# Start-up and window scheduling: six PSUM banks for the first maxima, projections before router logits, fewer zero-fill DMAs, a shorter three-part split and three more window steps

A Trainium2 kernel in raw Bass, reviewed for correctness before it was run.

## The reference

~~~python
import numpy as np
import jax
import jax.numpy as jnp
def _softmax(x, axis=-1):
    return jax.nn.softmax(x, axis=axis)
def _gelu(x):
    return jax.nn.gelu(x, approximate=True)
def _silu(x):
    return jax.nn.silu(x)
def _sigmoid(x):
    return jax.nn.sigmoid(x)
def _layernorm(x, axis=-1, eps=1e-05):
    m = jnp.mean(x, axis=axis, keepdims=True)
    v = jnp.var(x, axis=axis, keepdims=True)
    return (x - m) / jnp.sqrt(v + eps)
def _scatter_add(tgt, idx, src, axis=0):
    return tgt.at[idx].add(src)
def _segment_sum(src, seg, n):
    return jax.ops.segment_sum(src, seg, n)
kernel_name = 'mk_recurrent_d1_jaxref_r8_478c8e'
def setup_inputs(seed: int=0):
    np.random.seed(seed)
    _w = jnp.asarray
    def _L0_attn_setup():
        import math
        import jax, jax.numpy as jnp
        import numpy as np
        NUM_BUCKETS = 32
        MAX_DISTANCE = 128
        HEADS = 16
        D_MODEL = 128
        SEQ = 128
        BATCH = 4
        SCALE = (D_MODEL // HEADS) ** (-0.5)
        def _rel_pos_bucket_causal(seq_len):
            pos = jnp.arange(seq_len)
            n = jnp.maximum(pos[:, None] - pos[None, :], 0)
            max_exact = NUM_BUCKETS // 2
            val_large = max_exact + (jnp.log(jnp.maximum(n, 1).astype(jnp.float32) / max_exact) / math.log(MAX_DISTANCE / max_exact) * (NUM_BUCKETS - max_exact)).astype(jnp.int32)
            val_large = jnp.minimum(val_large, NUM_BUCKETS - 1)
            return jnp.where(n < max_exact, n, val_large)
        key = jax.random.key(seed)
        ks = jax.random.split(key, 6)
        s = 0.02
        return {'x': jax.random.normal(ks[0], (BATCH, SEQ, D_MODEL), jnp.float32), 'Wq': jax.random.normal(ks[1], (D_MODEL, D_MODEL), jnp.float32) * s, 'bq': jnp.zeros((D_MODEL,), jnp.float32), 'Wk': jax.random.normal(ks[2], (D_MODEL, D_MODEL), jnp.float32) * s, 'bk': jnp.zeros((D_MODEL,), jnp.float32), 'Wv': jax.random.normal(ks[3], (D_MODEL, D_MODEL), jnp.float32) * s, 'bv': jnp.zeros((D_MODEL,), jnp.float32), 'Wo': jax.random.normal(ks[4], (D_MODEL, D_MODEL), jnp.float32) * s, 'bo': jnp.zeros((D_MODEL,), jnp.float32), 'rel_emb': jax.random.normal(ks[5], (NUM_BUCKETS, HEADS), jnp.float32) * s}
    _L0_attn_in = _L0_attn_setup()
    def _L0_ffn_setup():
        import jax, jax.numpy as jnp
        import numpy as np
        E, D, F = (16, 128, 256)
        B, N = (2, 256)
        LN_EPS = 1e-05
        key = jax.random.key(seed)
        ks = jax.random.split(key, 8)
        s = 0.02
        return {'x': jax.random.normal(ks[0], (B, N, D), dtype=jnp.float32), 'router_w': jax.random.normal(ks[1], (E, D), dtype=jnp.float32) * s, 'router_b': jnp.zeros((E,), dtype=jnp.float32), 'w1': jax.random.normal(ks[2], (E, F, D), dtype=jnp.float32) * s, 'w2': jax.random.normal(ks[3], (E, D, F), dtype=jnp.float32) * s, 'w3': jax.random.normal(ks[4], (E, F, D), dtype=jnp.float32) * s, 'ln_g': jnp.ones((E, D), dtype=jnp.float32), 'ln_b': jnp.zeros((E, D), dtype=jnp.float32)}
    _L0_ffn_in = _L0_ffn_setup()
    _d = {'L0_attn_x': _L0_attn_in['x'], 'L0_attn_Wq': _L0_attn_in['Wq'], 'L0_attn_bq': _L0_attn_in['bq'], 'L0_attn_Wk': _L0_attn_in['Wk'], 'L0_attn_bk': _L0_attn_in['bk'], 'L0_attn_Wv': _L0_attn_in['Wv'], 'L0_attn_bv': _L0_attn_in['bv'], 'L0_attn_Wo': _L0_attn_in['Wo'], 'L0_attn_bo': _L0_attn_in['bo'], 'L0_attn_rel_emb': _L0_attn_in['rel_emb'], 'L0_ffn_router_w': _L0_ffn_in['router_w'], 'L0_ffn_router_b': _L0_ffn_in['router_b'], 'L0_ffn_w1': _L0_ffn_in['w1'], 'L0_ffn_w2': _L0_ffn_in['w2'], 'L0_ffn_w3': _L0_ffn_in['w3'], 'L0_ffn_ln_g': _L0_ffn_in['ln_g'], 'L0_ffn_ln_b': _L0_ffn_in['ln_b']}
    _x0 = _d['L0_attn_x']
    _d['L0_attn_x'] = jax.random.normal(jax.random.fold_in(jax.random.key(seed), 1), (1, 2048, 128), dtype=_x0.dtype)
    del _x0
    return _d
def reference(L0_attn_x, L0_attn_Wq, L0_attn_bq, L0_attn_Wk, L0_attn_bk, L0_attn_Wv, L0_attn_bv, L0_attn_Wo, L0_attn_bo, L0_attn_rel_emb, L0_ffn_router_w, L0_ffn_router_b, L0_ffn_w1, L0_ffn_w2, L0_ffn_w3, L0_ffn_ln_g, L0_ffn_ln_b):
    def _L0_attn_ref(x, Wq, bq, Wk, bk, Wv, bv, Wo, bo, rel_emb):
        import math
        import jax, jax.numpy as jnp
        import numpy as np
        NUM_BUCKETS = 32
        MAX_DISTANCE = 128
        HEADS = 16
        D_MODEL = 128
        SEQ = 128
        BATCH = 4
        SCALE = (D_MODEL // HEADS) ** (-0.5)
        def _rel_pos_bucket_causal(seq_len):
            pos = jnp.arange(seq_len)
            n = jnp.maximum(pos[:, None] - pos[None, :], 0)
            max_exact = NUM_BUCKETS // 2
            val_large = max_exact + (jnp.log(jnp.maximum(n, 1).astype(jnp.float32) / max_exact) / math.log(MAX_DISTANCE / max_exact) * (NUM_BUCKETS - max_exact)).astype(jnp.int32)
            val_large = jnp.minimum(val_large, NUM_BUCKETS - 1)
            return jnp.where(n < max_exact, n, val_large)
        b, n, d = x.shape
        h, hd = (HEADS, d // HEADS)
        q = (x @ Wq.T + bq).reshape(b, n, h, hd).transpose(0, 2, 1, 3)
        k = (x @ Wk.T + bk).reshape(b, n, h, hd).transpose(0, 2, 1, 3)
        v = (x @ Wv.T + bv).reshape(b, n, h, hd).transpose(0, 2, 1, 3)
        sim = jnp.einsum('bhid,bhjd->bhij', q, k)
        rp_bucket = _rel_pos_bucket_causal(n)
        bias = rel_emb[rp_bucket]
        sim = sim + jnp.transpose(bias, (2, 0, 1)) * SCALE
        i = jnp.arange(n)
        causal = jnp.where(i[None, :] > i[:, None], -jnp.inf, 0.0).astype(sim.dtype)
        sim = sim + causal
        attn = jax.nn.softmax(sim, axis=-1)
        out = jnp.einsum('bhij,bhjd->bhid', attn, v)
        out = out.transpose(0, 2, 1, 3).reshape(b, n, d)
        return out @ Wo.T + bo
    def _L0_ffn_ref(x, router_w, router_b, w1, w2, w3, ln_g, ln_b):
        import jax, jax.numpy as jnp
        import numpy as np
        E, D, F = (16, 128, 256)
        B, N = (2, 256)
        LN_EPS = 1e-05
        Bx, Nx, Dx = x.shape
        xf = x.reshape(-1, Dx)
        logits = xf @ router_w.T + router_b
        probs = jax.nn.softmax(logits, axis=-1)
        top_w, top_e = jax.lax.top_k(probs, 2)
        top_w = top_w / jnp.sum(top_w, axis=-1, keepdims=True)
        def body(acc, params):
            W1, W2, W3, gm, bt, eid = params
            h = jax.nn.silu(xf @ W1.T) * (xf @ W3.T)
            y = h @ W2.T
            mu = jnp.mean(y, axis=-1, keepdims=True)
            var = jnp.var(y, axis=-1, keepdims=True)
            yn = (y - mu) / jnp.sqrt(var + LN_EPS) * gm + bt
            coeff = jnp.sum(jnp.where(top_e == eid, top_w, 0.0), axis=-1)
            return (acc + coeff[:, None] * yn, None)
        eids = jnp.arange(router_w.shape[0], dtype=top_e.dtype)
        out, _ = jax.lax.scan(body, jnp.zeros_like(xf), (w1, w2, w3, ln_g, ln_b, eids))
        return out.reshape(Bx, Nx, Dx)
    x = L0_attn_x
    xn = _layernorm(x, axis=-1)
    s = _L0_attn_ref(xn, L0_attn_Wq, L0_attn_bq, L0_attn_Wk, L0_attn_bk, L0_attn_Wv, L0_attn_bv, L0_attn_Wo, L0_attn_bo, L0_attn_rel_emb)
    g = _silu(_L0_ffn_ref(xn, L0_ffn_router_w, L0_ffn_router_b, L0_ffn_w1, L0_ffn_w2, L0_ffn_w3, L0_ffn_ln_g, L0_ffn_ln_b))
    x = x + s * g
    return x
_drawn_inputs = setup_inputs
def setup_inputs(seed=0):
    import zlib
    import numpy as np
    out = dict(_drawn_inputs(seed))
    spreads = {'L0_attn_bq': (0.0, 0.8),
     'L0_attn_bk': (0.0, 2.0),
     'L0_attn_bv': (0.0, 0.8),
     'L0_attn_bo': (0.0, 0.1),
     'L0_ffn_router_b': (0.0, 0.29),
     'L0_ffn_ln_g': (1.0, 0.6),
     'L0_ffn_ln_b': (0.0, 0.8)}
    factors = {'L0_attn_Wq': 8.0,
     'L0_attn_Wk': 8.0,
     'L0_attn_Wv': 8.0,
     'L0_attn_Wo': 6.817,
     'L0_attn_rel_emb': 54.804}
    for name, (base, spread) in spreads.items():
        noise = np.random.default_rng([zlib.crc32(name.encode()), seed]).standard_normal(out[name].shape)
        drawn = base * np.exp(spread * noise) if base else spread * noise
        out[name] = jnp.asarray(drawn.astype(out[name].dtype))
    for name, factor in factors.items():
        out[name] = (out[name] * factor).astype(out[name].dtype)
    return out
~~~

## The kernel before

This version passed the check below.

Parts that the change does not touch are left out, as marked.

~~~python
from contextlib import ExitStack
import numpy as np
import concourse.bass as bass
from concourse import mybir
F32 = mybir.dt.float32
BF16 = mybir.dt.bfloat16
I32 = mybir.dt.int32
U32 = mybir.dt.uint32
ALU = mybir.AluOpType
ACT = mybir.ActivationFunctionType
AX = mybir.AxisListType
P = 128
N = 2048
D = 128
H = 16
HD = D // H
T = N // P
QC = 4
CH = QC * P
C = T // QC
GH = 4
G = H // GH
PARTS = 3
PROD = PARTS * PARTS * HD
ROWS = PROD + PARTS
BUCKETS = 32
MAX_DISTANCE = 128
SCALE = HD ** -0.5
SPAN = 3 * P
MASKED = -3.0e38
EPS = 1e-5
VW = 16
COLS = P // GH
SAFE_SUM = 1.0e30
E = 16
FF = 256
TOP = 2
SLOT_TILES = N * TOP // P + E - 1
LOOP_TILES = 48
NB = 4
WB = 8
AHEAD = WB - 2
MADE_TILES = LOOP_TILES + AHEAD
WROW = 2 * FF + FF + 2 * D
# ... lines 45 to 52 left out
STEPS = [(c, j) for c in range(C) for j in interleaved(c)]
FIRST_STEP = [min(u for u, (c, _) in enumerate(STEPS) if c == k) for k in range(C)]
LAST_STEP = [max(u for u, (c, _) in enumerate(STEPS) if c == k) for k in range(C)]
NS = len(STEPS)
PAIRS = GH // 2
BIASED = [(c, j) for c, j in STEPS if j >= QC * c - 1]
PRIME = 4
ST_BUFS = 3
P_BUFS = 2
# ... lines 62 to 87 left out
def build(nc, x, w_t, bqk, rows, rel, router_t, experts, hot, mask, ident, tri, iota, partition, ones, out):
    ctx = ExitStack()
    def sb(name, shape, dt=F32):
        return ctx.enter_context(nc.sbuf_tensor(name, shape, dt))
    def sem(name):
        return ctx.enter_context(nc.semaphore(name))
    parts_dram = nc.dram_tensor("parts_dram", [2, H, PARTS, HD, N], BF16).ap()
    shift_dram = nc.dram_tensor("shift_dram", [2, PARTS, GH * T, P], BF16).ap()
    bias_dram = nc.dram_tensor("bias_dram", [H, SPAN], F32).ap()
    slots_in = nc.dram_tensor("slots_in", [MADE_TILES * P, D], F32).ap()
    slots_out = nc.dram_tensor("slots_out", [LOOP_TILES * P, D], F32).ap()
    with ctx:
        w_sb = sb("w_sb", [D, 4, D])
        bqk_sb = sb("bqk_sb", [D, 2])
        row_sb = sb("row_sb", [1, 2 * D + E])
        rel_sb = sb("rel_sb", [BUCKETS, H])
        router_sb = sb("router_sb", [D, E])
        ident_sb = sb("ident_sb", [P, P])
        tri_sb = sb("tri_sb", [P, 2, P], BF16)
        iota_sb = sb("iota_sb", [P, 64])
        part_sb = sb("part_sb", [P, 1])
        one_row = sb("one_row", [1, P])
        zeros = sb("zeros", [P, 2 * D])
        xn = sb("xn", [P, T, D])
        attended = xn
        xnT = sb("xnT", [D, N])
        xnT_keys = sb("xnT_keys", [D, N])
        st6 = sb("st6", [P, T, 6])
        mv = sb("mv", [P, T, 2])
        rstd = sb("rstd", [P, T])
        var_eps = sb("var_eps", [P, T])
        neg_half = sb("neg_half", [P, T])
        bias_pm = sb("bias_pm", [P, H, 2 * P])
        aug = [sb(f"aug{b}", [P, 2, GH, N], BF16) for b in range(2)]
        v_all = sb("v_all", [P, T, D])
# ... lines 123 to 187 left out
        ps = ctx.enter_context(nc.psum_tensor("ps", [P, 8, CH], F32))
# ... lines 189 to 214 left out
        logits_in_psum = sem("logits_in_psum")
        top_ready = sem("top_ready")
        e2_ready = sem("e2_ready")
        routed_ready = sem("routed_ready")
        counts_in_psum = sem("counts_in_psum")
        slots_ready = sem("slots_ready")
        zeros_set = sem("zeros_set")
        slots_zeroed = sem("slots_zeroed")
        slots_filled = sem("slots_filled")
        v_ones_set = sem("v_ones_set")
        PRE_PROJ = 3 * C
        CONSTS = 7
        WEIGHTS = 4
        def attention_sems(tag):
            names = ("aug_in v_ready shift_ready shift_out shift_in scores_ready biased probs_ready "
                     "pv_done out_copied misc_ready misc_free out_done").split()
            return {n: sem(f"{tag}_{n}") for n in names}
        att = attention_sems("att")
        exact = attention_sems("exact")
        exact_done = sem("exact_done")
        exact_max_ready = sem("exact_max_ready")
        exact_max_free = sem("exact_max_free")
        largest_sum_ready = sem("largest_sum_ready")
        largest_sum_turned = sem("largest_sum_turned")
        redo_known = sem("redo_known")
# ... lines 240 to 253 left out
        y_stats_ready = sem("y_stats_ready")
        y_rstd_ready = sem("y_rstd_ready")
        slot_y_ready = sem("slot_y_ready")
        slot_y_out = [sem(f"slot_y_out{b}") for b in range(NB)]
        chosen_in = [sem(f"chosen_in{c}") for c in range(C)]
        mixed_ready = sem("mixed_ready")
        tanh_ready = sem("tanh_ready")
        result_ready = sem("result_ready")
        result_out = sem("result_out")
        MISC_G = T + 1 + C
        light = [u for u, (c, j) in enumerate(STEPS) if j < QC * c]
        out_turn = {min(u for u in light if u >= LAST_STEP[c] + 3): c for c in range(C - 1)}
        rest = [u for u in light if u not in out_turn and u >= FIRST_STEP[2] - 4]
        window_at = {u: t for t, u in enumerate(rest[:T])}
        shift_at = rest[T]
        def apart(engine):
            engine.sem_inc(passed, 1)
        def pe_window(s, b, tile, uses):
            nc.tensor.wait_ge(s["misc_free"], PRIME + uses)
            for h in range(GH):
                cols = slice(tile * P, (tile + 1) * P)
                last = nc.tensor.matmul(misc_ps[:, h * P:(h + 1) * P], aug[b][0:PROD, 0, h, cols],
                                        aug[b][0:PROD, 1, h, cols], start=True, stop=True)
            last.then_inc(s["misc_ready"], 1)
        def pe_shift(s, uses):
            nc.tensor.wait_ge(s["misc_free"], PRIME + uses)
            nc.tensor.wait_ge(s["shift_ready"], 1 + 2 * s["groups_shifted"])
            apart(nc.tensor)
            nc.tensor.transpose(misc_ps[0:GH * T, 0:P], neg_max[:, :], ident_sb[:, :]).then_inc(s["misc_ready"], 1)
        def pe_out_turn(s, q, c, uses):
            nc.tensor.wait_ge(s["out_copied"], PRIME + q + 1)
            nc.tensor.wait_ge(s["misc_free"], PRIME + uses)
            for t in range(QC):
                last = nc.tensor.transpose(misc_ps[:, t * P:(t + 1) * P], o_sb[c % 2][:, t * P:(t + 1) * P],
                                           ident_sb[:, :])
            last.then_inc(s["misc_ready"], 1)
        def pe_pv(s, g, b, u):
            c, j = STEPS[u]
# ... lines 292 to 297 left out
            for h in range(GH):
                last = nc.tensor.matmul(out_ps[h * COLS:h * COLS + VW, col:CH], v_aug[b][:, j, h, :],
                                        prob[u % P_BUFS][:, h, 0:n], start=(u in FIRST_STEP), stop=(u in LAST_STEP),
                                        skip_group_check=True)
            last.then_inc(s["pv_done"], 1)
        def pe_scores(s, g, b, u, pair):
            c, j = STEPS[u]
# ... lines 305 to 309 left out
            for i in range(2):
                h = 2 * pair + i
                nc.tensor.matmul(pair_ps[k % ST_BUFS][:, i, 0:n], aug[b][:, 1, h, j * P:(j + 1) * P],
                                 aug[b][:, 0, h, first * P:first * P + n],
                                 start=True, stop=True).then_inc(s["scores_ready"], 1)
        def pe_group(s, g, b, prepare):
            misc = s["misc_first"] + g * s["misc_group"]
# ... lines 317 to 342 left out
        def act_group(s, g, b):
            for u, (c, j) in enumerate(STEPS):
                n = (QC * (c + 1) - max(j, QC * c)) * P
                for pair in range(PAIRS):
                    k = PAIRS * u + pair
                    if (c, j) in BIASED:
                        nc.scalar.wait_ge(s["biased"], g * (GH * len(BIASED)) + GH * BIASED.index((c, j)) + 2 * (pair + 1))
                    else:
                        nc.scalar.wait_ge(s["scores_ready"], PRIME + g * (GH * NS) + 2 * (k + 1))
                    if pair == 0:
                        nc.scalar.wait_ge(s["pv_done"], PRIME + g * NS + u - P_BUFS + 1)
                    nc.scalar.activation(prob[u % P_BUFS][:, 2 * pair:2 * pair + 2, 0:n],
                                         pair_ps[k % ST_BUFS][:, :, 0:n], ACT.Exp).then_inc(s["probs_ready"], 1)
        def dve_window(s, steps, head, tile, uses):
            nc.vector.wait_ge(s["misc_ready"], uses + 1)
            steps.did(nc.vector.tensor_tensor(scored[:, :].rearrange("p (h k) -> p h k", h=GH),
                                              misc_ps[:, :].rearrange("p (h k) -> p h k", h=GH),
                                              bias_pm[:, bass.ds(head, GH), 0:P], ALU.add))
            steps.wait()
            nc.vector.reduce_max(row_max[:, :, tile:tile + 1], scored[:, :].rearrange("p (h k) -> p h k", h=GH),
                                 AX.X).then_inc(s["misc_free"], 1)
        def dve_shift(s, steps, uses):
            nc.vector.wait_ge(s["misc_free"], PRIME + uses)
            nc.vector.tensor_scalar(neg_max[:, :], row_max[:, :, :].rearrange("p h t -> p (h t)"), -1.0, None,
                                    ALU.mult).then_inc(s["shift_ready"], 1)
            nc.vector.wait_ge(s["misc_ready"], uses + 1)
            steps.did(nc.vector.tensor_copy(shift_f[:, :], misc_ps[0:GH * T, 0:P]))
            steps.wait()
            for a in range(PARTS):
# ... lines 372 to 379 left out
        def dve_out_copy(s, g, c):
            nc.vector.wait_ge(s["pv_done"], PRIME + g * NS + LAST_STEP[c] + 1)
            nc.vector.tensor_copy(o_sb[c % 2][:, :], out_ps[:, :]).then_inc(s["out_copied"], 1)
        def dve_out_norm(s, steps, head, c, uses):
            nc.vector.wait_ge(s["misc_ready"], uses + 1)
            view = misc_ps[:, :].rearrange("p (t h v) -> p t h v", t=QC, h=GH)
            tiles = slice(QC * c, QC * c + QC)
# ... lines 387 to 390 left out
            for t in range(QC):
                last = nc.vector.tensor_tensor(to[:, t], view[:, t, :, 0:HD],
                                               l_rcp[:, t, :].unsqueeze(2).to_broadcast([P, GH, HD]), ALU.mult)
            last.then_inc(s["misc_free"], 1)
        def dve_group(s, steps, g, head, next_head):
            prepare = next_head is not None
            misc = s["misc_first"] + g * s["misc_group"]
# ... lines 398 to 422 left out
        DVE_WINDOW = 1
        DVE_SHIFT = 1 + 2 * (PARTS - 1)
        DVE_GROUP = T * DVE_WINDOW + DVE_SHIFT + C
# ... lines 426 to 429 left out
        def sync_aug(s, b, head):
            first = head * HD * N
            for kp in range(PARTS):
                row = kp * PARTS * HD
                q_rows = bass.AP(parts_dram.tensor, PARTS * first, [[N, PARTS * HD], [PARTS * HD * N, GH], [1, N]])
                nc.sync.dma_start(aug[b][row:row + PARTS * HD, 0, :, :], q_rows).then_inc(s["aug_in"], 16)
                for qp in range(PARTS):
                    k_rows = bass.AP(parts_dram.tensor, PARTS * (P * N + first) + kp * HD * N,
# ... lines 438 to 446 left out
        AUG_DMAS = PARTS * (1 + PARTS)
        def next_head(n, half):
            return (2 * n + 1) * GH if half == 0 else 2 * GH
        MAX_UNITS = [(t, k) for t in range(T) for k in range(t // QC + 1)]
        def pe_maxima(s, g, b):
            nc.tensor.wait_ge(s["aug_in"], 16 * AUG_DMAS * (g + 1))
            nc.tensor.wait_ge(s["probs_ready"], PRIME + g * (PAIRS * NS))
            for v, (t, k) in enumerate(MAX_UNITS):
                n = (min(QC * (k + 1), t + 1) - QC * k) * P
                nc.tensor.wait_ge(exact_max_free, PRIME + g * len(MAX_UNITS) + v)
                for h in range(GH):
                    last = nc.tensor.matmul(ps[:, h, 0:n], aug[b][0:PROD, 0, h, t * P:(t + 1) * P],
                                            aug[b][0:PROD, 1, h, k * CH:k * CH + n], start=True, stop=True)
                last.then_inc(exact_max_ready, 1)
        def dve_maxima(steps, g, head):
            for v, (t, k) in enumerate(MAX_UNITS):
                tiles = range(QC * k, min(QC * (k + 1), t + 1))
# ... lines 464 to 476 left out
        DVE_MAXIMA = sum(tile >= t - 1 for t, k in MAX_UNITS for tile in range(QC * k, min(QC * (k + 1), t + 1))) + T
        att["misc_first"], att["misc_group"] = T + 1, MISC_G
        exact["misc_first"], exact["misc_group"] = 1, C + 1
        def redo_needed(engine):
            engine.wait_ge(redo_known, 1)
            return engine.value_load(redo[0:1, 0:1], min_val=0, max_val=1)
        def padding(b, side):
            return aug[b][P // 2:P, side, :, :].rearrange("p h n -> p (h n)").bitcast(F32)
        block = ctx.enter_context(nc.Block())
        @block.sync
        def _(sync):
            sync.dma_start(ident_sb[:, :], ident).then_inc(consts_in, 16)
            for c in range(C):
                tokens = x[c * CH:(c + 1) * CH, :].rearrange("(t p) d -> p t d", p=P)
                sync.dma_start(x_sb[:, QC * c:QC * (c + 1), :], tokens).then_inc(x_in[c], 16)
            sync.dma_start(w_sb[:, :, :], w_t).then_inc(weights_in, 16)
            sync.dma_start(bqk_sb[:, :], bqk).then_inc(weights_in, 16)
            sync.dma_start(row_sb[:, :], rows).then_inc(weights_in, 16)
            sync.dma_start(router_sb[:, :], router_t).then_inc(weights_in, 16)
            sync.wait_ge(zeros_set, 1)
            for s in range(0, MADE_TILES, 2):
                sync.dma_start(slots_in[s * P:(s + 2) * P, :].rearrange("(t p) d -> p t d", p=P),
                               zeros[:, :].rearrange("p (t d) -> p t d", t=2)).then_inc(slots_zeroed, 16)
            sync.wait_ge(bias_rows_ready, 1)
            sync.dma_start(bias_dram, bias_rows).then_inc(bias_rows_out, 16)
            sync.wait_ge(bias_rows_out, 16)
            sync.dma_start(bias_pm[:, :, :], bass.AP(bias_dram.tensor, 0, [[1, P], [SPAN, H], [1, 2 * P]])
                           ).then_inc(bias_in, 16)
            for side in range(2):
                for a in range(PARTS):
                    sync.wait_ge(parts_ready, side * PARTS + a + 1)
                    rows_a = bass.AP(parts_dram.tensor, (side * P * PARTS + a * HD) * N,
                                     [[PARTS * HD * N, H], [N, HD], [1, N]])
                    sync.dma_start(rows_a, qk_part[:, side, a, :]).then_inc(parts_out, 16)
            sync.wait_ge(padding_set, 3)
            for b in range(2):
                sync.dma_start(aug[b][PROD:ROWS, 1, :, :].rearrange("p h n -> p (h n)"), ones).then_inc(aug_ones_in, 16)
            sync.wait_ge(parts_out, 16 * 2 * PARTS)
            sync_aug(att, 0, 0)
            sync_shift(att, 0, 0)
            sync.wait_ge(padding_set, 4)
            with sync.Fori(0, G // 2) as n:
                for half in range(2):
                    g = 2 * n + half
                    sync.wait_ge(att["scores_ready"], PRIME + g * (GH * NS))
                    sync_aug(att, 1 - half, next_head(n, half))
                    sync_shift(att, 1 - half, g + 1)
            sync.wait_ge(att["aug_in"], 16 * AUG_DMAS * (G + 1))
            sync.wait_ge(att["shift_in"], 16 * (G + 1))
            with sync.If(redo_needed(sync)):
                with sync.Fori(0, G) as g:
# ... lines 528 to 534 left out
            for s in range(NB):
                sync.dma_start(slot_x[s], slots_in[s * P:(s + 1) * P, :]).then_inc(slot_x_in[s], 16)
            with sync.Fori(0, LOOP_TILES // WB) as n:
                for i in range(WB):
                    s = n * WB + i
                    b = i % NB
                    sync.wait_ge(slot_xT_in_psum, s + 1)
                    sync.dma_start(slot_x[b], slots_in[bass.ds((s + NB) * P, P), :]).then_inc(slot_x_in[b], 16)
                    sync.wait_ge(slot_y_ready, PRIME + s + 1)
                    sync.dma_start(slots_out[bass.ds(s * P, P), :], slot_y[b]).then_inc(slot_y_out[b], 16)
# ... lines 545 to 552 left out
        def _(pool):
            steps = Steps(nc.gpsimd, pool_done)
            nc.gpsimd.memset(zeros[:, :], 0.0).then_inc(zeros_set, 1)
            nc.gpsimd.memset(one_row[:, :], 1.0).then_inc(one_row_set, 1)
            steps.did(nc.gpsimd.memset(neg_half[:, :], -0.5))
            pool.wait_ge(stats_ready, T)
            steps.did(nc.gpsimd.tensor_scalar(var_eps[:, :], mv[:, :, 1], EPS, None, ALU.add))
            steps.wait()
            nc.gpsimd.tensor_tensor(rstd[:, :], var_eps[:, :], neg_half[:, :], ALU.pow).then_inc(rstd_ready, 1)
            pool.wait_ge(rstd_ready, 1)
            for b, side in ((0, 0), (0, 1), (1, 1)):
                nc.gpsimd.memset(padding(b, side), 0.0).then_inc(padding_set, 1)
            pool.wait_ge(padding_set, 3)
            nc.gpsimd.memset(v_aug[0][:, :, :, :], 1.0).then_inc(v_ones_set, 1)
            pool.wait_ge(proj_ready, PRE_PROJ)
            nc.gpsimd.memset(v_aug[1][:, :, :, :], 1.0).then_inc(v_ones_set, 1)
            pool.wait_ge(v_ones_set, 2)
            pool_v(att, 0, 0)
            pool.wait_ge(slots_zeroed, 16 * (MADE_TILES // 2))
            pool.wait_ge(slots_ready, 1)
            pool.wait_ge(att["v_ready"], 1)
            nc.gpsimd.memset(padding(1, 0), 0.0).then_inc(padding_set, 1)
            pool.wait_ge(padding_set, 4)
            for t in range(T):
                for k in range(TOP):
                    pool.indirect_dma_start(
                        out=slots_in[:, :], out_offset=bass.IndirectOffsetOnAxis(ap=slot_i[:, k, t:t + 1], axis=0),
                        in_=xn[:, t, :], in_offset=None).then_inc(slots_filled, 16)
            with pool.Fori(0, G // 2) as n:
                for half in range(2):
                    g = 2 * n + half
                    pool.wait_ge(att["pv_done"], PRIME + g * NS)
                    apart(pool)
                    pool_v(att, 1 - half, next_head(n, half))
            pool.wait_ge(att["v_ready"], G + 1)
            with pool.If(redo_needed(pool)):
                with pool.Fori(0, G) as g:
# ... lines 590 to 593 left out
            pool.wait_ge(attended_ready, C)
            pool.wait_ge(att["shift_in"], 16 * (G + 1))
            def fetch(s, b):
                nc.gpsimd.tensor_copy(wrow_now[:, b:b + 1], wrow_i[:, bass.ds(s, 1)]).then_inc(idx_ready, 1)
# ... lines 598 to 604 left out
            with pool.Fori(0, LOOP_TILES // WB) as n:
                for i in range(WB):
# ... lines 607 to 611 left out
                    apart(pool)
                    nc.gpsimd.tensor_scalar(y_eps[:, :], y_mv[:, i % 2, 1:2], EPS, None, ALU.add).then_inc(y_rstd_ready, 1)
                    pool.wait_ge(y_rstd_ready, 2 * s + 1)
                    apart(pool)
# ... lines 616 to 628 left out
                        out=chosen[k][:, t, :], out_offset=None, in_=slots_out[:, :],
                        in_offset=bass.IndirectOffsetOnAxis(ap=slot_i[:, k, t:t + 1], axis=0)
                        ).then_inc(chosen_in[t // QC], 16)
        @block.tensor
        def _(pe):
            pe.wait_ge(consts_in, 16 * CONSTS)
            for t in range(T):
                pe.wait_ge(xn_ready, t + 1)
                nc.tensor.transpose(ps[:, t // QC, (t % QC) * P:(t % QC + 1) * P], xn[:, t, :], ident_sb[:, :]
                                    ).then_inc(xT_in_psum, 1)
            nc.tensor.matmul(ps[0:H, 7, 0:SPAN], rel_sb[:, :], hot_sb, start=True, stop=True).then_inc(bias_in_psum, 1)
            pe.wait_ge(weights_in, 16 * WEIGHTS)
            pe.wait_ge(one_row_set, 1)
            for t in range(T):
                pe.wait_ge(xT_ready, t // QC + 1)
                nc.tensor.matmul(ps[:, 6, t * E:(t + 1) * E], xnT[:, t * P:(t + 1) * P], router_sb[:, :],
                                 start=True, stop=False)
                last = nc.tensor.matmul(ps[:, 6, t * E:(t + 1) * E], one_row[:, :], row_sb[:, 2 * D:2 * D + E],
                                        start=False, stop=True)
            last.then_inc(logits_in_psum, 1)
            for i in range(2 * C):
                c = i % C
                if i >= 2:
                    pe.wait_ge(proj_ready, i - 1)
                nc.tensor.matmul(ps[:, 4 + i % 2, :], w_sb[:, i // C, :], xnT[:, c * CH:(c + 1) * CH],
                                 start=True, stop=True).then_inc(proj_in_psum, 1)
            for c in range(C):
                i = 2 * C + c
                pe.wait_ge(proj_ready, i - 1)
                pe.wait_ge(xT_keys_ready, c + 1)
                for t in range(QC):
                    to = ps[:, 4 + i % 2, t * P:(t + 1) * P]
                    tok = (QC * c + t) * P
                    nc.tensor.matmul(to, xnT_keys[:, tok:tok + P], w_sb[:, 2, :], start=True, stop=False)
                    last = nc.tensor.matmul(to, one_row[:, :], row_sb[:, 0:D], start=False, stop=True)
                last.then_inc(proj_in_psum, 1)
            pe.wait_ge(routed_ready, 1)
            for k in range(2):
                last = nc.tensor.matmul(ps[:, 7, k * T * E:(k + 1) * T * E], tri_sb[:, k, :],
                                        is_routed[:, :, :].rearrange("p t e -> p (t e)"), start=True, stop=True)
            last.then_inc(counts_in_psum, 1)
            pe.wait_ge(slots_ready, 1)
            pe.wait_ge(proj_ready, PRE_PROJ)
            pe.wait_ge(aug_ones_in, 32)
            pe.wait_ge(att["aug_in"], 16 * AUG_DMAS)
            for t in range(T):
                pe_window(att, 0, t, t)
            att["groups_shifted"] = 0
            pe_shift(att, T)
            with pe.Fori(0, G // 2) as n:
                for half in range(2):
                    pe_group(att, 2 * n + half, half, True)
            pe.wait_ge(largest_sum_ready, 1)
            nc.tensor.transpose(misc_ps[0:1, 0:P], largest_sum[:, :], ident_sb[:, :]).then_inc(largest_sum_turned, 1)
            with pe.If(redo_needed(pe)):
                with pe.Fori(0, G) as g:
                    pe_maxima(exact, g, 0)
                    exact["groups_shifted"] = g
                    pe_shift(exact, g * exact["misc_group"])
                    pe_group(exact, g, 0, False)
                pe.wait_ge(exact["misc_free"], PRIME + G * exact["misc_group"])
            for t in range(T):
                last = nc.tensor.transpose(ps[:, t // QC, (t % QC) * P:(t % QC + 1) * P], o_all[:, t, :], ident_sb[:, :])
                if t % QC == QC - 1:
                    last.then_inc(o_transposed, 1)
            for c in range(C):
                pe.wait_ge(oT_ready, c + 1)
                for t in range(QC):
                    to = ps[:, 4 + c % 2, t * P:(t + 1) * P]
                    tok = (QC * c + t) * P
                    if c >= 2 and t == 0:
                        pe.wait_ge(attended_ready, c - 1)
                    nc.tensor.matmul(to, oT[:, tok:tok + P], w_sb[:, 3, :], start=True, stop=False)
                    last = nc.tensor.matmul(to, one_row[:, :], row_sb[:, D:2 * D], start=False, stop=True)
                last.then_inc(y_in_psum, 1)
            def turn(s, i):
                pe.wait_ge(slot_x_in[i % NB], 16 * (round_of(s, i) + 1))
                nc.tensor.transpose(ps[:, 2 + i % 2, 0:P], slot_x[i % NB], ident_sb[:, :]).then_inc(slot_xT_in_psum, 1)
            def up(s, i):
                pe.wait_ge(slot_xT_ready, s + 1)
                pe.wait_ge(expert_in[i % WB], 16 * (round_of(s, i, WB) + 1))
                for f in range(2 * FF // P):
                    last = nc.tensor.matmul(ps[:, i % 2, f * P:(f + 1) * P], expert_w[i % WB][:, f * P:(f + 1) * P],
                                            slot_xT[i % NB], start=True, stop=True)
                last.then_inc(up_in_psum, 1)
            def round_of(s, i, buffers=NB):
                return s // buffers if type(s) is int else s_round[0] * (WB // buffers) + i // buffers
            s_round = [0]
            pe.wait_ge(attended_ready, C)
            turn(0, 0)
            turn(1, 1)
            up(0, 0)
            with pe.Fori(0, LOOP_TILES // WB) as n:
                s_round[0] = n
                for i in range(WB):
                    s = n * WB + i
                    pe.wait_ge(hidden_ready, PRIME + s)
                    up(s + 1, i + 1)
                    pe.wait_ge(slot_xT_ready, s + 1)
                    turn(s + 2, i + 2)
                    pe.wait_ge(hidden_ready, PRIME + s + 1)
                    pe.wait_ge(slot_y_ready, PRIME + s - 1)
                    for f in range(FF // P):
                        last = nc.tensor.matmul(ps[:, 4 + i % 2, 0:D], hidden[i % 2][:, f * P:(f + 1) * P],
                                                expert_w[i][:, 2 * FF + f * D:2 * FF + (f + 1) * D],
                                                start=(f == 0), stop=(f == FF // P - 1))
                    last.then_inc(down_in_psum, 1)
        @block.scalar
        def _(act):
# ... lines 738 to 762 left out
            nc.scalar.activation(e2[:, :], e2[:, :], ACT.Exp).then_inc(e2_ready, 1)
            act.wait_ge(parts_out, 16 * 2 * PARTS)
            with act.Fori(0, G // 2) as n:
                for half in range(2):
# ... lines 767 to 771 left out
            for c in range(C):
                act.wait_ge(o_transposed, c + 1)
                nc.scalar.copy(oT[:, c * CH:(c + 1) * CH], ps[:, c, :]).then_inc(oT_ready, 1)
            def turned(s, i):
                act.wait_ge(slot_xT_in_psum, s + 1)
# ... lines 777 to 794 left out
        def _(dve):
# ... lines 796 to 804 left out
            for t in range(T):
                if t % QC == 0:
                    dve.wait_ge(x_in[t // QC], 16)
                steps.did(nc.vector.bn_stats(st6[:, t, :], x_sb[:, t, :]))
            for t in range(T):
                if t == 0:
                    steps.wait()
                nc.vector.bn_aggr(mv[:, t, :], st6[:, t, :]).then_inc(stats_ready, 1)
            dve.wait_ge(rstd_ready, 1)
            for t in range(T):
                nc.vector.tensor_scalar(xn[:, t, :], x_sb[:, t, :], mv[:, t, 0:1], rstd[:, t:t + 1],
                                        ALU.subtract, ALU.mult).then_inc(xn_ready, 1)
            dve.wait_ge(bias_in_psum, 1)
            dve.wait_ge(consts_in, 16 * CONSTS)
            nc.vector.scalar_tensor_tensor(out=bias_rows, in0=ps[0:H, 7, 0:SPAN], scalar=SCALE,
                                           in1=mask_sb, op0=ALU.mult, op1=ALU.add).then_inc(bias_rows_ready, 1)
            for side in range(2):
                dve.wait_ge(proj_ready, C * (side + 1))
                for a in range(PARTS):
                    nc.vector.tensor_copy(qk_part[:, side, a, :], qkT[:, side, :]).then_inc(parts_ready, 1)
                    if a < PARTS - 1:
                        dve.wait_ge(parts_ready, side * PARTS + a + 1)
                        steps.did(nc.vector.tensor_tensor(qkT[:, side, :], qkT[:, side, :], qk_part[:, side, a, :],
                                                          ALU.subtract))
                        steps.wait()
            dve.wait_ge(logits_in_psum, 1)
            steps.did(nc.vector.tensor_copy(logits[:, :, :].rearrange("p t e -> p (t e)"), ps[:, 6, 0:T * E]))
            steps.wait()
            steps.did(nc.vector.memset(out_ps, 0.0))
            for t in range(T):
                steps.did(nc.vector.max(top[:, t, :], logits[:, t, :]))
            steps.wait()
            for t in range(T):
                steps.did(nc.vector.max_index(top_i[:, t, :], top[:, t, :], logits[:, t, :]))
            nc.vector.tensor_tensor(e2[:, :], top[:, :, 1], top[:, :, 0], ALU.subtract).then_inc(top_ready, 1)
            steps.wait()
            steps.did(nc.vector.tensor_copy(top_f[:, :, :], top_i[:, :, 0:TOP]))
            steps.wait()
# ... lines 843 to 847 left out
            nc.vector.tensor_tensor(is_routed[:, :, :], is_choice[:, 0, :, :], is_choice[:, 1, :, :],
                                    ALU.add).then_inc(routed_ready, 1)
            dve.wait_ge(e2_ready, 1)
            steps.did(nc.vector.tensor_scalar(e2p1[:, :], e2[:, :], 1.0, None, ALU.add))
            steps.wait()
            steps.did(nc.vector.reciprocal(weight[:, 0, :], e2p1[:, :]))
            steps.wait()
            steps.did(nc.vector.tensor_tensor(weight[:, 1, :], weight[:, 0, :], e2[:, :], ALU.mult))
            dve.wait_ge(counts_in_psum, 1)
            steps.did(nc.vector.memset(before[:, 0, :], 0.0))
            steps.wait()
# ... lines 859 to 891 left out
                compared[:, :, :], start_e[:, 1:E + 1].unsqueeze(1).to_broadcast([P, MADE_TILES, E]),
                iota_sb[:, 0:MADE_TILES].unsqueeze(2).to_broadcast([P, MADE_TILES, E]), ALU.is_le))
            steps.wait()
            steps.did(nc.vector.reduce_sum(wrow_f[:, :], compared[:, :, :], AX.X))
            steps.wait()
            steps.did(nc.vector.tensor_scalar(wrow_f[:, :], wrow_f[:, :], float(E - 1), float(P), ALU.min, ALU.mult))
            steps.wait()
            steps.did(nc.vector.tensor_scalar(wrow_f[:, :], wrow_f[:, :], part_sb[:, 0:1], None, ALU.add))
            steps.wait()
            nc.vector.tensor_copy(wrow_i[:, :], wrow_f[:, :]).then_inc(slots_ready, 1)
            dve.wait_ge(bias_in, 16)
            for t in range(T):
                dve_window(att, steps, 0, t, t)
            dve_shift(att, steps, T)
            with dve.Fori(0, G // 2) as n:
                steps.round(n, 2 * DVE_GROUP)
                for half in range(2):
                    dve_group(att, steps, 2 * n + half, (2 * n + half) * GH, next_head(n, half))
            steps.rounds_end(G // 2)
            dve.wait_ge(att["misc_free"], PRIME + att["misc_first"] + G * MISC_G)
            nc.vector.reduce_max(largest_sum[:, :], l_all[:, :, :].rearrange("p t h -> p (t h)"), AX.X
                                 ).then_inc(largest_sum_ready, 1)
            dve.wait_ge(largest_sum_turned, 1)
            steps.did(nc.vector.reduce_max(largest_row[:, :], misc_ps[0:1, 0:P], AX.X))
            steps.wait()
            nc.vector.tensor_scalar(redo[:, :], largest_row[:, :], SAFE_SUM, None, ALU.is_gt).then_inc(redo_known, 1)
            again = Steps(nc.vector, exact_done)
            with dve.If(redo_needed(dve)):
# ... lines 920 to 924 left out
                again.rounds_end(G)
                dve.wait_ge(exact["misc_free"], PRIME + G * exact["misc_group"])
            dve.wait_ge(slots_filled, 16 * TOP * T)
            for c in range(C):
                dve.wait_ge(y_in_psum, c + 1)
                nc.vector.tensor_copy(attended[:, QC * c:QC * (c + 1), :].rearrange("p t d -> p (t d)"),
                                      ps[:, 4 + c % 2, :]).then_inc(attended_ready, 1)
            def activate(s, i):
                bank = ps[:, i % 2, :]
                dve.wait_ge(gate_ready, s + 1)
                steps.did(nc.vector.scalar_tensor_tensor(out=gate[i % 2], in0=gate[i % 2], scalar=1.0,
                                                         in1=bank[:, 0:FF], op0=ALU.add, op1=ALU.mult))
# ... lines 937 to 941 left out
            with dve.Fori(0, LOOP_TILES // WB) as n:
                steps.round(n, 4 * WB)
                for i in range(WB):
                    s = n * WB + i
                    dve.wait_ge(down_in_psum, s + 1)
                    y = ps[:, 4 + i % 2, 0:D]
                    steps.did(nc.vector.bn_stats(y_st6[:, :], y))
# ... lines 949 to 951 left out
                    activate(s + 1, i + 1)
                    dve.wait_ge(y_stats_ready, s + 1)
                    dve.wait_ge(y_rstd_ready, 2 * (s + 1))
                    steps.did(nc.vector.tensor_scalar(y_norm[:, :], y, y_mv[:, i % 2, 0:1], y_rstd[:, i % 2:i % 2 + 1],
                                                      ALU.subtract, ALU.mult))
# ... lines 957 to 959 left out
                    steps.wait()
                    dve.wait_ge(slot_y_out[i % NB], 16 * (n * (WB // NB) + i // NB + 1))
                    nc.vector.tensor_tensor(slot_y[i % NB], y_gain[:, :], expert_w[i][:, 3 * FF + D:WROW],
                                            ALU.add).then_inc(slot_y_ready, 1)
# ... lines 964 to 987 left out
def kernel(**inputs):
# ... lines 989 to 1016 left out
    for name, a in arrays.items():
        given[f"in_{name}"] = np.ascontiguousarray(a)
        args.append(nc.dram_tensor(f"in_{name}", a.shape, mybir.dt.from_np(a.dtype), kind="ExternalInput").ap())
    args.append(nc.dram_tensor("out", (N, D), F32, kind="ExternalOutput").ap())
# ... lines 1021 to 1024 left out
~~~

## The change

The change shortens the path to the first attention group and the tail of each group. The first sixteen maxima windows rotate through the six score banks instead of one, so TensorE can run ahead of VectorE, and the q/k projections are issued before the router logits. The third bf16 part is written directly by the subtraction, and the slot buffer is cleared by three broadcast DMAs from a smaller zero tile. Three more steps may carry a window, so the shift for the next group starts earlier.

~~~diff
--- before.py
+++ after.py
@@ -106,9 +106,9 @@
         tri_sb = sb("tri_sb", [P, 2, P], BF16)
         iota_sb = sb("iota_sb", [P, 64])
         part_sb = sb("part_sb", [P, 1])
         one_row = sb("one_row", [1, P])
-        zeros = sb("zeros", [P, 2 * D])
+        zeros = sb("zeros", [P, D])
         xn = sb("xn", [P, T, D])
         attended = xn
         xnT = sb("xnT", [D, N])
         xnT_keys = sb("xnT_keys", [D, N])
@@ -223,8 +223,10 @@
         slots_filled = sem("slots_filled")
         v_ones_set = sem("v_ones_set")
         PRE_PROJ = 3 * C
         CONSTS = 7
+        FIRST_BANKS = 2 * ST_BUFS
+        ZEROED = 18
         WEIGHTS = 4
         def attention_sems(tag):
             names = ("aug_in v_ready shift_ready shift_out shift_in scores_ready biased probs_ready "
                      "pv_done out_copied misc_ready misc_free out_done").split()
@@ -262,18 +264,20 @@
         result_out = sem("result_out")
         MISC_G = T + 1 + C
         light = [u for u, (c, j) in enumerate(STEPS) if j < QC * c]
         out_turn = {min(u for u in light if u >= LAST_STEP[c] + 3): c for c in range(C - 1)}
-        rest = [u for u in light if u not in out_turn and u >= FIRST_STEP[2] - 4]
+        both = (FIRST_STEP[2] + 7, FIRST_STEP[3] + 5, FIRST_STEP[3] + 9)
+        rest = sorted(u for u in (*light, *both) if u not in out_turn and u >= FIRST_STEP[2] - 4)
         window_at = {u: t for t, u in enumerate(rest[:T])}
         shift_at = rest[T]
         def apart(engine):
             engine.sem_inc(passed, 1)
-        def pe_window(s, b, tile, uses):
-            nc.tensor.wait_ge(s["misc_free"], PRIME + uses)
+        def pe_window(s, b, tile, uses, bank=None, banks=1):
+            to = misc_ps if bank is None else ps[:, bank, :]
+            nc.tensor.wait_ge(s["misc_free"], PRIME + max(uses - banks + 1, 0) if banks > 1 else PRIME + uses)
             for h in range(GH):
                 cols = slice(tile * P, (tile + 1) * P)
-                last = nc.tensor.matmul(misc_ps[:, h * P:(h + 1) * P], aug[b][0:PROD, 0, h, cols],
+                last = nc.tensor.matmul(to[:, h * P:(h + 1) * P], aug[b][0:PROD, 0, h, cols],
                                         aug[b][0:PROD, 1, h, cols], start=True, stop=True)
             last.then_inc(s["misc_ready"], 1)
         def pe_shift(s, uses):
             nc.tensor.wait_ge(s["misc_free"], PRIME + uses)
@@ -352,12 +356,13 @@
                     if pair == 0:
                         nc.scalar.wait_ge(s["pv_done"], PRIME + g * NS + u - P_BUFS + 1)
                     nc.scalar.activation(prob[u % P_BUFS][:, 2 * pair:2 * pair + 2, 0:n],
                                          pair_ps[k % ST_BUFS][:, :, 0:n], ACT.Exp).then_inc(s["probs_ready"], 1)
-        def dve_window(s, steps, head, tile, uses):
+        def dve_window(s, steps, head, tile, uses, bank=None):
+            scores = misc_ps if bank is None else ps[:, bank, :]
             nc.vector.wait_ge(s["misc_ready"], uses + 1)
             steps.did(nc.vector.tensor_tensor(scored[:, :].rearrange("p (h k) -> p h k", h=GH),
-                                              misc_ps[:, :].rearrange("p (h k) -> p h k", h=GH),
+                                              scores.rearrange("p (h k) -> p h k", h=GH),
                                               bias_pm[:, bass.ds(head, GH), 0:P], ALU.add))
             steps.wait()
             nc.vector.reduce_max(row_max[:, :, tile:tile + 1], scored[:, :].rearrange("p (h k) -> p h k", h=GH),
                                  AX.X).then_inc(s["misc_free"], 1)
@@ -493,11 +498,11 @@
             sync.dma_start(bqk_sb[:, :], bqk).then_inc(weights_in, 16)
             sync.dma_start(row_sb[:, :], rows).then_inc(weights_in, 16)
             sync.dma_start(router_sb[:, :], router_t).then_inc(weights_in, 16)
             sync.wait_ge(zeros_set, 1)
-            for s in range(0, MADE_TILES, 2):
-                sync.dma_start(slots_in[s * P:(s + 2) * P, :].rearrange("(t p) d -> p t d", p=P),
-                               zeros[:, :].rearrange("p (t d) -> p t d", t=2)).then_inc(slots_zeroed, 16)
+            for s in range(0, MADE_TILES, ZEROED):
+                sync.dma_start(slots_in[s * P:(s + ZEROED) * P, :].rearrange("(t p) d -> p t d", p=P),
+                               zeros[:, :].unsqueeze(1).to_broadcast([P, ZEROED, D])).then_inc(slots_zeroed, 16)
             sync.wait_ge(bias_rows_ready, 1)
             sync.dma_start(bias_dram, bias_rows).then_inc(bias_rows_out, 16)
             sync.wait_ge(bias_rows_out, 16)
             sync.dma_start(bias_pm[:, :, :], bass.AP(bias_dram.tensor, 0, [[1, P], [SPAN, H], [1, 2 * P]])
@@ -567,9 +572,9 @@
             pool.wait_ge(proj_ready, PRE_PROJ)
             nc.gpsimd.memset(v_aug[1][:, :, :, :], 1.0).then_inc(v_ones_set, 1)
             pool.wait_ge(v_ones_set, 2)
             pool_v(att, 0, 0)
-            pool.wait_ge(slots_zeroed, 16 * (MADE_TILES // 2))
+            pool.wait_ge(slots_zeroed, 16 * (MADE_TILES // ZEROED))
             pool.wait_ge(slots_ready, 1)
             pool.wait_ge(att["v_ready"], 1)
             nc.gpsimd.memset(padding(1, 0), 0.0).then_inc(padding_set, 1)
             pool.wait_ge(padding_set, 4)
@@ -637,22 +642,24 @@
                 nc.tensor.transpose(ps[:, t // QC, (t % QC) * P:(t % QC + 1) * P], xn[:, t, :], ident_sb[:, :]
                                     ).then_inc(xT_in_psum, 1)
             nc.tensor.matmul(ps[0:H, 7, 0:SPAN], rel_sb[:, :], hot_sb, start=True, stop=True).then_inc(bias_in_psum, 1)
             pe.wait_ge(weights_in, 16 * WEIGHTS)
+            for i in range(2 * C):
+                c = i % C
+                if i < C:
+                    pe.wait_ge(xT_ready, c + 1)
+                if i >= 2:
+                    pe.wait_ge(proj_ready, i - 1)
+                nc.tensor.matmul(ps[:, 4 + i % 2, :], w_sb[:, i // C, :], xnT[:, c * CH:(c + 1) * CH],
+                                 start=True, stop=True).then_inc(proj_in_psum, 1)
             pe.wait_ge(one_row_set, 1)
             for t in range(T):
                 pe.wait_ge(xT_ready, t // QC + 1)
                 nc.tensor.matmul(ps[:, 6, t * E:(t + 1) * E], xnT[:, t * P:(t + 1) * P], router_sb[:, :],
                                  start=True, stop=False)
                 last = nc.tensor.matmul(ps[:, 6, t * E:(t + 1) * E], one_row[:, :], row_sb[:, 2 * D:2 * D + E],
                                         start=False, stop=True)
             last.then_inc(logits_in_psum, 1)
-            for i in range(2 * C):
-                c = i % C
-                if i >= 2:
-                    pe.wait_ge(proj_ready, i - 1)
-                nc.tensor.matmul(ps[:, 4 + i % 2, :], w_sb[:, i // C, :], xnT[:, c * CH:(c + 1) * CH],
-                                 start=True, stop=True).then_inc(proj_in_psum, 1)
             for c in range(C):
                 i = 2 * C + c
                 pe.wait_ge(proj_ready, i - 1)
                 pe.wait_ge(xT_keys_ready, c + 1)
@@ -671,9 +678,9 @@
             pe.wait_ge(proj_ready, PRE_PROJ)
             pe.wait_ge(aug_ones_in, 32)
             pe.wait_ge(att["aug_in"], 16 * AUG_DMAS)
             for t in range(T):
-                pe_window(att, 0, t, t)
+                pe_window(att, 0, t, t, t % FIRST_BANKS, FIRST_BANKS)
             att["groups_shifted"] = 0
             pe_shift(att, T)
             with pe.Fori(0, G // 2) as n:
                 for half in range(2):
@@ -819,15 +826,17 @@
             nc.vector.scalar_tensor_tensor(out=bias_rows, in0=ps[0:H, 7, 0:SPAN], scalar=SCALE,
                                            in1=mask_sb, op0=ALU.mult, op1=ALU.add).then_inc(bias_rows_ready, 1)
             for side in range(2):
                 dve.wait_ge(proj_ready, C * (side + 1))
-                for a in range(PARTS):
+                for a in range(PARTS - 1):
                     nc.vector.tensor_copy(qk_part[:, side, a, :], qkT[:, side, :]).then_inc(parts_ready, 1)
-                    if a < PARTS - 1:
-                        dve.wait_ge(parts_ready, side * PARTS + a + 1)
+                    dve.wait_ge(parts_ready, side * PARTS + a + 1)
+                    if a < PARTS - 2:
                         steps.did(nc.vector.tensor_tensor(qkT[:, side, :], qkT[:, side, :], qk_part[:, side, a, :],
                                                           ALU.subtract))
                         steps.wait()
+                nc.vector.tensor_tensor(qk_part[:, side, PARTS - 1, :], qkT[:, side, :], qk_part[:, side, PARTS - 2, :],
+                                        ALU.subtract).then_inc(parts_ready, 1)
             dve.wait_ge(logits_in_psum, 1)
             steps.did(nc.vector.tensor_copy(logits[:, :, :].rearrange("p t e -> p (t e)"), ps[:, 6, 0:T * E]))
             steps.wait()
             steps.did(nc.vector.memset(out_ps, 0.0))
@@ -900,9 +909,9 @@
             steps.wait()
             nc.vector.tensor_copy(wrow_i[:, :], wrow_f[:, :]).then_inc(slots_ready, 1)
             dve.wait_ge(bias_in, 16)
             for t in range(T):
-                dve_window(att, steps, 0, t, t)
+                dve_window(att, steps, 0, t, t, t % FIRST_BANKS)
             dve_shift(att, steps, T)
             with dve.Fori(0, G // 2) as n:
                 steps.round(n, 2 * DVE_GROUP)
                 for half in range(2):
~~~

## The check

The check is the build for the chip, then a run in the instruction-level simulator with its race detector on. The run must end, and the outputs must be finite and agree with the reference within bounds. The ways it can end:

A. it passes
B. a data race: two accesses to the same memory (SBUF, PSUM or DRAM) that nothing orders, a PSUM bank conflict among them
C. a semaphore race: a wait that different increments can meet, or an increment or clear that is not ordered with a wait and can change what the wait sees
D. deadlock or hang: instructions wait on each other for ever, whether the build finds the cycle, the simulator stops, or the run times out
E. NaN or inf turns up in an output or on the way
F. wrong values: finite, but they differ from the reference by more than the check allows
G. a read of memory that was never written or still holds another tile's data, or an access out of bounds
H. the build refuses the kernel: no space, an operand or instruction that the hardware rules do not allow, or a check of the builder such as low-precision accumulation
I. the chip stops the program with an error

## The review, before the run

**First windows, PSUM.** Window t writes bank t % 6. `FIRST_BANKS = 2 * ST_BUFS` matches the three score pairs, banks 0–5.
- PE waits for `misc_free >= PRIME + max(t - 5, 0)`. Window 6 needs PRIME+1, which window 0's `reduce_max` supplies, and window 15 needs PRIME+10, supplied by window 9, its predecessor in bank 3.
- That increment follows `steps.wait()` on the add that read PSUM, so the bank is free.
- DVE waits for `misc_ready >= t + 1`. Only PE raises it, in order, so running ahead does no harm.
- Earlier users of the banks are closed. Banks 0–3 (transposes) are covered by `xT_ready` up to 4 and `xT_keys_ready` up to 4. Banks 4 and 5 are covered by `proj_ready, PRE_PROJ`.
- Afterwards `pe_shift(att, T)` waits for PRIME+16. The first scores follow it on PE, so they cannot overwrite a bank still being read.

**`scored`, one buffer.** This place deserves the least trust. Previously PE waited for `reduce_max` of window t-1 before producing window t. That round trip also ordered the read of `scored` before the next add's write. Now window t may already be in PSUM, and only DVE program order separates that read from that write. This is a write after a read on one in-order queue. The read-after-write inside each window keeps its `steps.wait()`. The VectorE page's measured stale case is a read after a write, not this direction. A detector that demands a semaphore here as well would report it.

**`row_max`.** Each window writes its own tile column. `dve_shift` waits for PRIME+16 before reading.

**Projection order.**
- Projections 0–3 wait for `xT_ready, c + 1`. Projections 4–7 inherit all four chunks.
- Banks 4 and 5 alternate under `proj_ready, i - 1`.
- The logits still wait for `one_row_set` and use bank 6.
- DVE asks for the logits only after splitting both sides, and the split needs only projections, so no cycle appears. The V loop still begins at i = 8 with `proj_ready` 7.

**Three-part split.**
- Per side there are two copies and one subtraction raising `parts_ready`, still three. Sync's waits of 1 to 6 hold.
- The last subtraction reads `qk_part[..., 1, :]` after the wait on `parts_ready`, and reads `qkT` after `steps.wait()`.
- It subtracts in fp32 and rounds once to bf16, the same value as before. One `did` fewer per side is counted by `Steps` itself.

**Zero fill.**
- MADE_TILES = 54 and ZEROED = 18, so three DMAs raise `slots_zeroed` to 48. Pool waits for 16 * 3 = 48, and the slices end exactly at 54 * P.
- The source repeats a row with step 0, which is legal for a source. The destination names each element once. The whole smaller `zeros` is set by the memset before `zeros_set`.

**Extra window steps.**
- FIRST_STEP is 0, 4, 12, 24, so `both` is 19, 29, 33. If one of these were already in `light`, `rest` would hold a duplicate and `window_at` could lose a tile.
- The body of `interleaved` is not shown. Residue 1 in groups of c+1, or alternating far and near tiles, both make these three steps diagonal. The name and the explicit union with `light` agree.
- A biased step carrying a window is not new in kind. The tile j = QC*c-1 is both light and in `BIASED`, so it could already hold one.
- Each group still has T windows, one shift and C turns, so MISC_G = 21 and DVE_GROUP hold.
- In `pe_window`, `banks=1` takes the plain `PRIME + uses` branch, so no `max` is applied to a loop register.

**Build and numerics.** No new semaphore is added, SBUF use falls, and each window add has one PSUM input. The formulas are unchanged.

Chances: A 66%, B 18%, C 2%, D 7%, E 1%, F 2%, G 1%, H 2%, I 1%.

Forecast: A

## The result

The version failed with a data race.

~~~text
RaceCondition: Single-core race (core 0)
WRITE(scored) without proper synchronization with prior op READ(scored) which is DVE instruction #149, but this WRITE is only synchronized with DVE instructions through #148.
Prior Instruction I-5767 : DVE TensorReduce wait:S[dve_done]>=106 out=[dt.float32@row_max_set:[[64, 128], [16, 4]]] in=[dt.float32@scored_set:[[512, 128], [128, 4], [1, 128]]] op=AluOpType.max axis=AxisListType.X  update:S[att_misc_free]++1
Current Instruction I-5769 : DVE TensorTensor wait:S[att_misc_ready]>=2 out=[dt.float32@scored_set:[[512, 128], [1, 512]]] in=[dt.float32@ps_set+512:[[4096, 128], [1, 512]], dt.float32@bias_pm_set:[[4096, 128], [256, 4], [1, 128]]] op=AluOpType.add  update:S[dve_done]++1
~~~

## The repair

A later version passed the same check. Against the failing version:

~~~diff
--- before.py
+++ after.py
@@ -353,18 +353,20 @@
                         nc.scalar.wait_ge(s["biased"], g * (GH * len(BIASED)) + GH * BIASED.index((c, j)) + 2 * (pair + 1))
                     else:
                         nc.scalar.wait_ge(s["scores_ready"], PRIME + g * (GH * NS) + 2 * (k + 1))
                     if pair == 0:
                         nc.scalar.wait_ge(s["pv_done"], PRIME + g * NS + u - P_BUFS + 1)
                     nc.scalar.activation(prob[u % P_BUFS][:, 2 * pair:2 * pair + 2, 0:n],
                                          pair_ps[k % ST_BUFS][:, :, 0:n], ACT.Exp).then_inc(s["probs_ready"], 1)
         def dve_window(s, steps, head, tile, uses, bank=None):
             scores = misc_ps if bank is None else ps[:, bank, :]
+            if bank is not None:
+                nc.vector.wait_ge(s["misc_free"], PRIME + uses)
             nc.vector.wait_ge(s["misc_ready"], uses + 1)
             steps.did(nc.vector.tensor_tensor(scored[:, :].rearrange("p (h k) -> p h k", h=GH),
                                               scores.rearrange("p (h k) -> p h k", h=GH),
                                               bias_pm[:, bass.ds(head, GH), 0:P], ALU.add))
             steps.wait()
             nc.vector.reduce_max(row_max[:, :, tile:tile + 1], scored[:, :].rearrange("p (h k) -> p h k", h=GH),
                                  AX.X).then_inc(s["misc_free"], 1)
         def dve_shift(s, steps, uses):
             nc.vector.wait_ge(s["misc_free"], PRIME + uses)
~~~

## Why

The fault is a missing order between two VectorE instructions on the single buffer `scored`. Each window writes `scored` with the add and then reads it with `reduce_max`. The next window's add writes the whole buffer again.

The message identifies the pair. The prior instruction writes `row_max_set` at offset zero, which is tile 0, so it is the `reduce_max` of window 0. The current instruction waits for `att_misc_ready` >= 2 and reads `ps_set+512`. With 512 columns to a bank that is bank 1, so it is the add of window 1 (`uses` = 1).

Before the change, the order between these two ran through TensorE. `pe_window` waited for `misc_free` >= PRIME + 1, which the `reduce_max` of window 0 had to supply. Only then did its matmuls raise `misc_ready` to 2, and the add waits for that value. So the wait on `misc_ready` also meant that the earlier read of `scored` had finished.

The change replaces that wait with `PRIME + max(uses - banks + 1, 0)`. For window 1 this is PRIME + max(1 - 6 + 1, 0) = PRIME. TensorE may therefore fill bank 1 before window 0 has been reduced, and `misc_ready` >= 2 says nothing about `scored`.

No other wait fills the gap. The last `steps.wait()` before window 1's add waits for window 0's add, which stands before the reduce. The reduce raises `misc_free`, and VectorE does not wait on that semaphore until `dve_shift`. This fits the text "only synchronized with DVE instructions through #148", with the reduce being #149. That #148 is window 0's add is inferred from the code.

The same arithmetic leaves every first window from 1 to 15 uncovered. Even window 6, the first whose TensorE wait exceeds PRIME, needs only window 0's reduce, while its add needs window 5's. The six PSUM banks were rotated correctly, but the SBUF buffer behind them still has one copy.

The repair adds, for windows given a bank, `nc.vector.wait_ge(s["misc_free"], PRIME + uses)` before the add. In this phase only the reduces raise `misc_free`, one per window. PRIME + t is therefore reached exactly when the t earlier reduces have completed, including the last reader of `scored`. This is a real completion edge, so it cures the ordering and does not merely silence the check. It cannot deadlock: it waits only on reduces that stand earlier in the same engine's code.

The test `if bank is not None` leaves the in-loop windows alone. They use `banks=1`, so TensorE still waits for `PRIME + uses` and the old indirect order holds.

TensorE's wait is unchanged by the repair, so its run-ahead through the banks remains. The projection order, the shorter split, the broadcast zero fill and the three extra window steps are also unchanged, and the later version passed with all of them. They have nothing to do with this failure. A second `scored` buffer would be another approach; not run.

The evidence does not settle whether the two accesses ever overlapped in time, or whether any value came out wrong.

## On a chip

It is not settled whether this does harm on a chip. The Trainium skill's page "VectorE: DVE Perf Modes" measures stale data for a read after a write between two consecutive VectorE instructions without a semaphore, and says that the drain is no data-visibility fence, but it measures no write after a read like this one. Nothing shown demonstrates that window 1's add can overtake window 0's reads of `scored`.

## The review in hindsight

The review found the place and named the mechanism: "only DVE program order separates that read from that write". It even added "A detector that demands a semaphore here as well would report it", gave B 18%, and still chose A.

The step that went wrong is "This is a write after a read on one in-order queue." It took queue order as enough for the check because the measured stale case runs the other way. Absence of a measurement for this direction is no evidence that the race detector accepts it.

The old version's pass gave no such evidence either. There the pair was ordered by `misc_free` through TensorE to `misc_ready`, so that pass did not test program order alone for this pair. Once the review saw that this path was gone, the check's own definition came into question: two accesses to the same memory, with no wait left to order them.

The earlier line "so running ahead does no harm" was sound for the `misc_ready` count, of which it speaks, but it does not cover `scored`.

The doubt about `both` and the hidden `interleaved`, the zero-fill counts and the split were resolved correctly.

## What to carry to other kernels

When a producer is allowed to run ahead over more buffers, list every order its old wait supplied, including orders between two instructions of the consumer itself. A single scratch buffer behind the rotated ones still needs an order from its last read to its next write. The race detector in this check did not accept VectorE's program order for this write after a read, so a semaphore wait had to cover the earlier reader. For a wait on another semaphore, check that its chain of increments still includes that reader's completion.
